# A change to a kernel

A Trainium2 kernel in raw Bass. Each change is traced through the code before it is run; then its result is given, and at the end why.

## The inputs

From the reference program:

~~~python
kernel_name = 'mk_cond_resid_d2_seqx_r8_168db9'
~~~

The reference program's inputs, by name, type and shape:

~~~text
x: float32 [16, 128, 128]
fside_Bx8_0: float32 [16, 8]
condB_sharedgateprob: float32 [16]
itok_B_0_8: int32 [16]
L0_cond_Wg: float32 [8, 128, 512]
L0_cond_Wu: float32 [8, 128, 512]
L0_cond_Wd: float32 [8, 512, 128]
L0_cond_Sg: float32 [128, 512]
L0_cond_Su: float32 [128, 512]
L0_cond_Sd: float32 [512, 128]
L1_cond_W1: float32 [10, 128, 32]
L1_cond_b1: float32 [10, 32]
L1_cond_W2: float32 [10, 32, 128]
L1_cond_b2: float32 [10, 128]
L1_cond_gamma: float32 [10, 128]
L1_cond_beta: float32 [10, 128]
~~~

## The kernel

This version passes the check below. Lines that stand in the diff are not repeated here, as marked.

~~~python
from contextlib import ExitStack
import concourse.bass as bass
from concourse import mybir
P = 128
B, S, D = 16, 128, 128
NE, F = 9, 512
CHUNKS = F // P
TILES = 4
BATCHES = B // TILES
N = BATCHES * S
A = 32
LANGS = 10
LAG = 3
# ... lines 14 to 20 stand in the diff
HIDDEN_RESCALE = H_SCALE / (W_SCALE * X_SCALE)
OUT_RESCALE = 1.0 / (W_SCALE * H_SCALE)
F32 = mybir.dt.float32
F16 = mybir.dt.float16
I32 = mybir.dt.int32
# ... lines 26 to 39 stand in the diff
def build(nc, xT, weights, gates, language, w1, w2b2, b1, affine, out):
    with ExitStack() as ctx:
        def sb(name, shape, dt):
            return ctx.enter_context(nc.sbuf_tensor(name, shape, dt))
        def bank(name):
            return ctx.enter_context(nc.psum_tensor(name, [P, N], F32))
        def sem(name):
            return ctx.enter_context(nc.semaphore(name))
        x_full = sb("x_full", [P, TILES * N], F32)
        x_hi = sb("x_hi", [P, TILES * N], F16)
        x_lo = sb("x_lo", [P, TILES * N], F16)
        gx_hi = sb("gx_hi", [P, GX_SLOTS * N], F16)
        gx_lo = sb("gx_lo", [P, GX_SLOTS * N], F16)
        w_full = sb("w_full", [P, NE * W_COLS], F32)
        w_hi = sb("w_hi", [P, NE * W_COLS], F16)
        w_lo = sb("w_lo", [P, NE * W_COLS], F16)
        warm = sb("warm", [P, F], F16)
        gates_in = sb("gates_in", [P, B * NE], F32)
        rest = sb("rest", [P, B], F32)
        coef = sb("coef", [P, NE * B], F32)
        silu = sb("silu", [P, 2 * N], F32)
        hidden = sb("hidden", [P, 2 * N], F32)
        h_hi = sb("h_hi", [P, CHUNKS * N], F16)
        h_lo = sb("h_lo", [P, CHUNKS * N], F16)
        ident = sb("ident", [P, P], F32)
        ids = sb("ids", [1, B], I32)
        w1_sb = sb("w1_sb", [P, BATCHES * A], F32)
        w2b2_sb = sb("w2b2_sb", [A + 1, BATCHES * D], F32)
        b1_sb = sb("b1_sb", [A, BATCHES], F32)
        affine_sb = sb("affine_sb", [P, B * 2 * D], F32)
        x2T = sb("x2T", [P, N], F32)
        adapt_h = sb("adapt_h", [A + 1, N], F32)
        x2 = sb("x2", [P, N], F32)
        x2_beta = sb("x2_beta", [P, N], F32)
        y = sb("y", [P, N], F32)
        scaled = sb("scaled", [P, N], F32)
        result = sb("result", [P, TILES * N], F32)
        stats = sb("stats", [P, BATCHES * 6], F32)
        mean_sum = sb("mean_sum", [P, BATCHES], F32)
        mean_diff = sb("mean_diff", [P, BATCHES], F32)
        dev_sum = sb("dev_sum", [P, BATCHES], F32)
        between = sb("between", [P, BATCHES], F32)
        mean = sb("mean", [P, BATCHES], F32)
        var_eps = sb("var_eps", [P, BATCHES], F32)
        rstd = sb("rstd", [P, BATCHES], F32)
        minus_half = sb("minus_half", [P, BATCHES], F32)
        gate_ps = [bank("gate_ps0"), bank("gate_ps1")]
        up_ps = [bank("up_ps0"), bank("up_ps1")]
        moe_ps = [bank("moe_ps0"), bank("moe_ps1")]
        adapt_ps = bank("adapt_ps")
# ... lines 90 to 98 stand in the diff
        w0_loaded = [sem(f"w0_loaded{i}") for i in range(3)]
        w_loaded = [sem(f"w_loaded{e}") for e in range(1, NE)]
        adapter_loaded = sem("adapter_loaded")
        affine_loaded = sem("affine_loaded")
        stored = sem("stored")
        warm_ready = sem("warm_ready")
        coef_ready = sem("coef_ready")
        rest_ready = sem("rest_ready")
        x_hi_ready = sem("x_hi_ready")
        x_lo_ready = sem("x_lo_ready")
        x_rest_hi_ready = sem("x_rest_hi_ready")
        x_rest_ready = sem("x_rest_ready")
        w_hi_ready = sem("w_hi_ready")
        w_lo_ready = sem("w_lo_ready")
        gx_hi_ready = sem("gx_hi_ready")
        gx_lo_ready = sem("gx_lo_ready")
        gate_done = sem("gate_done")
        up_done = sem("up_done")
        down_done = sem("down_done")
        silu_ready = sem("silu_ready")
        hidden_ready = sem("hidden_ready")
        h_hi_ready = sem("h_hi_ready")
        h_lo_ready = sem("h_lo_ready")
        ident_zeroed = sem("ident_zeroed")
        consts_ready = sem("consts_ready")
        ones_ready = sem("ones_ready")
        x2T_ready = sem("x2T_ready")
        adapt_done = sem("adapt_done")
        x2_transposed = sem("x2_transposed")
        adapt_h_ready = sem("adapt_h_ready")
        x2_ready = sem("x2_ready")
        back_done = sem("back_done")
        y_ready = sem("y_ready")
        stats_ready = sem("stats_ready")
        halves_ready = sem("halves_ready")
        between_ready = sem("between_ready")
        mean_ready = sem("mean_ready")
        var_eps_ready = sem("var_eps_ready")
        rstd_ready = sem("rstd_ready")
        x2_beta_ready = sem("x2_beta_ready")
        scaled_ready = sem("scaled_ready")
        result_ready = sem("result_ready")
        def cols(tensor, index, width, rows=P):
            return tensor[0:rows, index * width:(index + 1) * width]
        def expert_w(tensor, e, third, f):
# ... lines 144 to 149 stand in the diff
        @block.sync
        def _(sp):
            sp.dma_start(cols(x_full, 0, N), xT[0]).then_inc(x_loaded[0], 16)
            for third in range(2):
                sp.dma_start(cols(w_full, third, F), weights[0, :, third * F:(third + 1) * F]).then_inc(w0_loaded[third], 16)
            sp.dma_start(cols(x_full, 1, N), xT[1]).then_inc(x_loaded[1], 16)
            sp.dma_start(cols(w_full, 2, F), weights[0, :, 2 * F:]).then_inc(w0_loaded[2], 16)
            for e in range(1, NE):
                sp.dma_start(cols(w_full, e, W_COLS), weights[e]).then_inc(w_loaded[e - 1], 16)
                if e in (2, 3):
                    sp.dma_start(cols(x_full, e, N), xT[e]).then_inc(x_loaded[e], 16)
            sp.wait_ge(ids_loaded, 16)
            def load_adapter(t):
                for q in range(BATCHES):
                    lang = sp.value_load(ids[0:1, t * BATCHES + q:t * BATCHES + q + 1], min_val=0, max_val=LANGS - 1)
                    one = bass.ds(lang, 1)
                    sp.dma_start(cols(w1_sb, q, A), w1[one].rearrange("l h a -> (l h) a")).then_inc(adapter_loaded, 16)
                    sp.dma_start(cols(w2b2_sb, q, D, A + 1),
                                 w2b2[one].rearrange("l a h -> (l a) h")).then_inc(adapter_loaded, 16)
                    sp.dma_start(b1_sb[:, q:q + 1], b1[one].rearrange("l a o -> (l a) o")).then_inc(adapter_loaded, 16)
            load_adapter(0)
            for b in range(B):
# ... lines 172 to 251 stand in the diff
            pe.wait_ge(warm_ready, 1)
            for _ in range(WARM_UP):
                nc.tensor.matmul(moe_ps[0][:, :], warm[:, 0:P], warm[:, :], start=True, stop=True)
# ... lines 255 to 294 stand in the diff
            act.dma_start(gates_in[:, :], gates.to_broadcast([P, B * NE])).then_inc(gates_loaded, 16)
            act.dma_start(ids[:, :], language).then_inc(ids_loaded, 16)
            def gated_x_hi(g, q):
                t, e = GROUPS[g]
                batch = t * BATCHES + q
                if t > 0 and e == 0 and q == 0:
                    act.wait_ge(x_loaded[t], 16)
                nc.scalar.activation(gx_part(gx_hi, g, q), cols(x_full, batch, S), ACT.Copy,
                                     scale=coef[:, e * B + batch:e * B + batch + 1]).then_inc(gx_hi_ready, 1)
            def weight_hi(e, third):
                if e == 0:
                    act.wait_ge(w0_loaded[third], 16)
                elif third == 0:
                    act.wait_ge(w_loaded[e - 1], 16)
                nc.scalar.activation(cols(w_hi, 3 * e + third, F), cols(w_full, 3 * e + third, F), ACT.Copy,
                                     scale=W_SCALE).then_inc(w_hi_ready, 1)
            def silu_of(n):
# ... lines 312 to 333 stand in the diff
            act.wait_ge(coef_ready, 1)
            for q in range(BATCHES):
                gated_x_hi(0, q)
            weight_hi(0, 1)
            for n in range(LAST + 1):
                silu_of(n)
                if n == 0:
                    weight_hi(0, 2)
                if n > 0:
                    hidden_hi(n - 1)
                if n in W_AT:
# ... lines 345 to 361 stand in the diff
                t, e = GROUPS[g]
                batch = t * BATCHES + q
                dve.wait_ge(gx_hi_ready, gx_count[g, q])
                nc.vector.scalar_tensor_tensor(out=gx_part(gx_lo, g, q), in0=cols(x_full, batch, S),
                                               scalar=coef[:, e * B + batch:e * B + batch + 1],
                                               in1=gx_part(gx_hi, g, q), op0=ALU.mult,
                                               op1=ALU.subtract).then_inc(gx_lo_ready, 1)
            def weight_lo(e, third):
                dve.wait_ge(w_hi_ready, 3 * e + third + 1)
                nc.vector.scalar_tensor_tensor(out=cols(w_lo, 3 * e + third, F), in0=cols(w_full, 3 * e + third, F),
                                               scalar=W_SCALE, in1=cols(w_hi, 3 * e + third, F), op0=ALU.mult,
                                               op1=ALU.subtract).then_inc(w_lo_ready, 1)
            def hidden_of(n):
                dve.wait_ge(silu_ready, n + 1)
# ... lines 376 to 444 stand in the diff
            nc.vector.tensor_tensor(cols(x_lo, 0, N), cols(x_full, 0, N), cols(x_hi, 0, N),
                                    ALU.subtract).then_inc(x_lo_ready, 1)
            weight_lo(0, 0)
            dve.wait_ge(coef_ready, 1)
            for q in range(BATCHES):
                gated_x_lo(0, q)
# ... lines 451 to 459 stand in the diff
                    hidden_lo(n - 1)
                if n in W_AT:
# ... lines 462 to 485 stand in the diff
            shared_in = gates_in[:, B * (NE - 1):]
            nc.gpsimd.tensor_scalar(rest[:, :], shared_in, -X_SCALE, X_SCALE, ALU.mult,
                                    ALU.add).then_inc(rest_ready, 1)
            nc.gpsimd.tensor_scalar(coef[:, (NE - 1) * B:], shared_in, X_SCALE, None, ALU.mult)
            pool.wait_ge(rest_ready, 1)
            per_expert = coef[:, 0:(NE - 1) * B].rearrange("p (e b) -> p e b", b=B)
            nc.gpsimd.tensor_tensor(per_expert, gates_in[:, 0:B * (NE - 1)].rearrange("p (b e) -> p e b", b=B),
                                    rest[:, :].rearrange("p (o b) -> p o b", o=1).to_broadcast([P, NE - 1, B]),
                                    ALU.mult).then_inc(coef_ready, 1)
            for t in range(1, TILES):
                pool.wait_ge(x_loaded[t], 16)
                nc.gpsimd.tensor_copy(cols(x_hi, t, N), cols(x_full, t, N)).then_inc(x_rest_hi_ready, 1)
                pool.wait_ge(x_rest_hi_ready, t)
                nc.gpsimd.tensor_tensor(cols(x_lo, t, N), cols(x_full, t, N), cols(x_hi, t, N),
                                        ALU.subtract).then_inc(x_rest_ready, 1)
            nc.gpsimd.memset(ident[:, :], 0.0).then_inc(ident_zeroed, 1)
            nc.gpsimd.memset(minus_half[:, :], -0.5).then_inc(ident_zeroed, 1)
            pool.wait_ge(ident_zeroed, 2)
            nc.gpsimd.affine_select(out=ident[:, :], in_=ident[:, :], compare_op=ALU.not_equal, fill=1.0, base=0,
                                    pattern=[[-1, P]], channel_multiplier=1).then_inc(consts_ready, 1)
            affine_v = affine_sb[:, :].rearrange("p (q two h) -> p q two h", two=2, h=D)
# ... lines 507 to 521 stand in the diff
    import concourse.bacc as bacc
    from concourse.bass_utils import run_bass_kernel_spmd
    a = {name: np.asarray(value) for name, value in inputs.items()}
    wg = np.concatenate([a["L0_cond_Wg"], a["L0_cond_Sg"][None]])
    wu = np.concatenate([a["L0_cond_Wu"], a["L0_cond_Su"][None]])
    wd = np.concatenate([a["L0_cond_Wd"], a["L0_cond_Sd"][None]])
    wd = wd.reshape(NE, CHUNKS, P, D).transpose(0, 2, 1, 3).reshape(NE, P, F)
    arrays = {
        "xT": a["x"].reshape(TILES, N, D).transpose(0, 2, 1),
        "weights": np.concatenate([wg, wu, wd], axis=2),
        "gates": np.concatenate([a["fside_Bx8_0"].reshape(1, -1), a["condB_sharedgateprob"].reshape(1, B)], axis=1),
        "language": a["itok_B_0_8"].reshape(1, B),
        "w1": a["L1_cond_W1"],
        "w2b2": np.concatenate([a["L1_cond_W2"], a["L1_cond_b2"][:, None]], axis=1),
        "b1": a["L1_cond_b1"][:, :, None],
        "affine": np.concatenate([a["L1_cond_gamma"], a["L1_cond_beta"]], axis=1),
    }
    nc = bacc.Bacc("TRN2", target_bir_lowering=False, num_devices=1)
    args = []
    for name in list(arrays):
        arrays[name] = np.ascontiguousarray(arrays[name])
        args.append(nc.dram_tensor(name, arrays[name].shape, mybir.dt.from_np(arrays[name].dtype),
                                   kind="ExternalInput").ap())
    out = nc.dram_tensor(_OUT, (TILES, S, BATCHES, D), F32, kind="ExternalOutput").ap()
    build(nc, *args, out)
    done = run_bass_kernel_spmd(nc, [arrays], core_ids=[0])
    return done.results[0][_OUT].transpose(0, 2, 1, 3).reshape(B, S, D)
~~~

## The check

Each version is built for the chip and then run in the instruction-level simulator with its race detector on. The run must end, and the outputs must be finite and agree with the reference within bounds. A version can fail by a data race, a semaphore race, a deadlock, NaN or inf, wrong values, a read of memory that it has not written, or a refusal by the build. The simulator fills memory that was never written with NaN and refuses most reads of bytes that still belong to an earlier tile.

## Change 1, to the kernel above

~~~diff
--- before.py
+++ after.py
@@ -14,7 +14,9 @@
 LN_EPS = 1e-5
 WARM_UP = 9
 W_COLS = 3 * F
-GX_SLOTS = 3
+GX_SLOTS = 4
+HALF = N // 2
+SPLIT = 3
 W_SCALE = 64.0
 X_SCALE = 8.0
 H_SCALE = 32.0
@@ -26,14 +28,26 @@
 ALU = mybir.AluOpType
 ACT = mybir.ActivationFunctionType
 GROUPS = [(t, e) for e in range(NE) for t in (0, 1)] + [(2, e) for e in range(NE)] + [(3, e) for e in range(NE)]
-STEPS = [(t, e, f) for t, e in GROUPS for f in range(CHUNKS)]
+WHOLE = [(t, e, f, 0, N) for t, e in GROUPS[:len(GROUPS) - SPLIT] for f in range(CHUNKS)]
+HALVES = [(TILES - 1, e, f, at, HALF) for at in (0, HALF) for e in range(NE - SPLIT, NE) for f in range(CHUNKS)]
+STEPS = WHOLE + HALVES
 LAST = len(STEPS) - 1
-DOWN_STEP = {t: max(n for n, (u, _, _) in enumerate(STEPS) if u == t) + LAG for t in range(TILES)}
-JOB_AT = [DOWN_STEP[0] + 1, DOWN_STEP[0] + 21, DOWN_STEP[2] + 1]
+def group_of(n):
+    return GROUPS.index(STEPS[n][:2])
+def down_step(t, at):
+    return max(n for n, s in enumerate(STEPS) if s[0] == t and s[3] <= at < s[3] + s[4]) + LAG
+JOBS = [(0, 0, BATCHES, down_step(0, 0) + 1), (1, 0, BATCHES, down_step(0, 0) + 21),
+        (2, 0, BATCHES, down_step(2, 0) + 1), (TILES - 1, 0, BATCHES // 2, down_step(TILES - 1, 0) + 1)]
+TAIL = (TILES - 1, BATCHES // 2, BATCHES // 2)
+def back_at(j):
+    return 4 if JOBS[j][2] == BATCHES else 3
+BEFORE = [sum(job[2] for job in JOBS[:j]) for j in range(len(JOBS) + 1)]
 GX_AT = {}
 for g in range(2, len(GROUPS)):
     for q in range(BATCHES):
-        GX_AT.setdefault(max(CHUNKS * (g - 1) - 1 + q, 0), []).append((g, q))
+        ahead = g - (len(GROUPS) - SPLIT - 1)
+        at = len(WHOLE) - 10 + 10 * (ahead * BATCHES + q) // 16 if ahead >= 0 else CHUNKS * (g - 1) - 1 + q
+        GX_AT.setdefault(max(at, 0), []).append((g, q))
 GX_AT[1] = [(1, 0), (1, 1)]
 GX_AT[2] = [(1, 2), (1, 3)]
 W_AT = {2 * CHUNKS * e + s: (e + 1, third) for e in range(NE - 1) for third, s in enumerate((2, 4, 6))}
@@ -90,9 +104,10 @@
         x2_ps = bank("x2_ps")
         back_ps = adapt_ps
         last_tile = TILES - 1
-        last_moe_ps = moe_ps[last_tile % 2]
-        tail_in_ps = [adapt_ps, moe_ps[0], x2_ps, last_moe_ps]
-        tail_y_ps = gate_ps + up_ps
+        last_moe_ps = moe_ps[0]
+        tail_in_ps = [adapt_ps, moe_ps[1]]
+        tail_x2_ps = [x2_ps, gate_ps[1]]
+        tail_y_ps = [gate_ps[0], up_ps[0]]
         gates_loaded = sem("gates_loaded")
         ids_loaded = sem("ids_loaded")
         x_loaded = [sem(f"x_loaded{t}") for t in range(TILES)]
@@ -144,6 +159,12 @@
             return cols(tensor, (e * 3 + third) * CHUNKS + f, P)
         def gx_part(tensor, g, q):
             return cols(tensor, (g % GX_SLOTS) * BATCHES + q, S)
+        def moe_bank(t, at):
+            return moe_ps[0] if at > 0 else moe_ps[t % 2]
+        def h_slot(tensor, n):
+            return tensor[:, n % CHUNKS * N:n % CHUNKS * N + STEPS[n][4]]
+        def pair_slot(tensor, n):
+            return tensor[:, n % 2 * N:n % 2 * N + STEPS[n][4]]
         gx_order = [(0, q) for q in range(BATCHES)] + [gq for n in sorted(GX_AT) for gq in GX_AT[n]]
         gx_count = {gq: i + 1 for i, gq in enumerate(gx_order)}
         block = ctx.enter_context(nc.Block())
@@ -172,80 +193,89 @@
                 lang = sp.value_load(ids[0:1, b:b + 1], min_val=0, max_val=LANGS - 1)
                 sp.dma_start(cols(affine_sb, b, 2 * D),
                              affine[bass.ds(lang, 1)].to_broadcast([P, 2 * D])).then_inc(affine_loaded, 16)
-            for t in range(TILES - 1):
-                sp.wait_ge(back_done, t + 1)
-                load_adapter(t + 1)
-                sp.wait_ge(result_ready, BATCHES * (t + 1))
-                sp.dma_start(out[t].rearrange("s b h -> s (b h)"), cols(result, t, N)).then_inc(stored, 16)
-            sp.wait_ge(result_ready, BATCHES * last_tile + BATCHES // 2)
-            sp.dma_start(out[last_tile, :, 0:BATCHES // 2].rearrange("s b h -> s (b h)"),
-                         cols(result, 2 * last_tile, N // 2)).then_inc(stored, 16)
-            sp.wait_ge(stored, 16 * (TILES - 1 + 2))
+            for j, (t, first, count, _) in enumerate(JOBS):
+                if t < last_tile:
+                    sp.wait_ge(back_done, j + 1)
+                    load_adapter(t + 1)
+                sp.wait_ge(result_ready, BEFORE[j + 1])
+                sp.dma_start(out[t, :, first:first + count].rearrange("s b h -> s (b h)"),
+                             result[:, t * N + first * S:t * N + (first + count) * S]).then_inc(stored, 16)
+            sp.wait_ge(result_ready, B - 1)
+            sp.dma_start(out[last_tile, :, BATCHES - 2], cols(result, B - 2, S)).then_inc(stored, 16)
+            sp.wait_ge(stored, 16 * (len(JOBS) + 2))
         @block.tensor
         def _(pe):
             def gate(n):
-                t, e, f = STEPS[n]
-                hi, lo, psum = expert_w(w_hi, e, 0, f), expert_w(w_lo, e, 0, f), gate_ps[n % 2][:, :]
+                t, e, f, at, width = STEPS[n]
+                hi, lo, psum = expert_w(w_hi, e, 0, f), expert_w(w_lo, e, 0, f), gate_ps[n % 2][:, 0:width]
+                x_at = slice(t * N + at, t * N + at + width)
                 if f == 0 and t == 0:
                     pe.wait_ge(w_hi_ready, 3 * e + 1)
                 if n > 1:
                     pe.wait_ge(silu_ready, n - 1)
                 if n == 0:
                     pe.wait_ge(x_hi_ready, 1)
-                nc.tensor.matmul(psum, hi, cols(x_hi, t, N), start=True, stop=False)
+                nc.tensor.matmul(psum, hi, x_hi[:, x_at], start=True, stop=False)
                 if n == 0:
                     pe.wait_ge(x_lo_ready, 1)
-                nc.tensor.matmul(psum, hi, cols(x_lo, t, N), start=False, stop=False)
+                nc.tensor.matmul(psum, hi, x_lo[:, x_at], start=False, stop=False)
                 if f == 0 and t == 0:
                     pe.wait_ge(w_lo_ready, 3 * e + 1)
-                nc.tensor.matmul(psum, lo, cols(x_hi, t, N), start=False, stop=True).then_inc(gate_done, 1)
+                nc.tensor.matmul(psum, lo, x_hi[:, x_at], start=False, stop=True).then_inc(gate_done, 1)
             def up(n):
-                t, e, f = STEPS[n]
-                g = n // CHUNKS
-                hi, lo, psum = expert_w(w_hi, e, 1, f), expert_w(w_lo, e, 1, f), up_ps[n % 2][:, :]
+                t, e, f, at, width = STEPS[n]
+                g = group_of(n)
+                hi, lo, psum = expert_w(w_hi, e, 1, f), expert_w(w_lo, e, 1, f), up_ps[n % 2][:, 0:width]
+                gx_at = slice(g % GX_SLOTS * N + at, g % GX_SLOTS * N + at + width)
                 if f == 0 and t == 0:
                     pe.wait_ge(w_hi_ready, 3 * e + 2)
                 if f == 0:
                     pe.wait_ge(gx_hi_ready, gx_count[g, BATCHES - 1])
                 if n > 1:
                     pe.wait_ge(hidden_ready, n - 1)
-                nc.tensor.matmul(psum, hi, cols(gx_hi, g % GX_SLOTS, N), start=True, stop=False)
+                nc.tensor.matmul(psum, hi, gx_hi[:, gx_at], start=True, stop=False)
                 if f == 0:
                     pe.wait_ge(gx_lo_ready, gx_count[g, BATCHES - 1])
-                nc.tensor.matmul(psum, hi, cols(gx_lo, g % GX_SLOTS, N), start=False, stop=False)
+                nc.tensor.matmul(psum, hi, gx_lo[:, gx_at], start=False, stop=False)
                 if f == 0 and t == 0:
                     pe.wait_ge(w_lo_ready, 3 * e + 2)
-                nc.tensor.matmul(psum, lo, cols(gx_hi, g % GX_SLOTS, N), start=False, stop=True).then_inc(up_done, 1)
+                nc.tensor.matmul(psum, lo, gx_hi[:, gx_at], start=False, stop=True).then_inc(up_done, 1)
             def down(n):
-                t, e, f = STEPS[n]
-                hi, lo, psum = expert_w(w_hi, e, 2, f), expert_w(w_lo, e, 2, f), moe_ps[t % 2][:, :]
+                t, e, f, at, width = STEPS[n]
+                hi, lo, psum = expert_w(w_hi, e, 2, f), expert_w(w_lo, e, 2, f), moe_bank(t, at)[:, at:at + width]
+                hi_slot, lo_slot = h_slot(h_hi, n), h_slot(h_lo, n)
                 if f == 0 and t == 0:
                     pe.wait_ge(w_lo_ready, 3 * e + 3)
                 if f == 0 and e == 0 and t > 1:
                     pe.wait_ge(x2T_ready, t - 1)
-                start, stop = e == 0 and f == 0, e == NE - 1 and f == CHUNKS - 1
+                if f == 0 and at > 0:
+                    pe.wait_ge(x2T_ready, 3)
+                start = f == 0 and e == (NE - SPLIT if at > 0 else 0)
+                stop = e == NE - 1 and f == CHUNKS - 1
                 pe.wait_ge(h_hi_ready, n + 1)
-                nc.tensor.matmul(psum, hi, cols(h_hi, f, N), start=start, stop=False)
-                nc.tensor.matmul(psum, lo, cols(h_hi, f, N), start=False, stop=False)
+                nc.tensor.matmul(psum, hi, hi_slot, start=start, stop=False)
+                nc.tensor.matmul(psum, lo, hi_slot, start=False, stop=False)
                 pe.wait_ge(h_lo_ready, n + 1)
-                nc.tensor.matmul(psum, hi, cols(h_lo, f, N), start=False, stop=stop).then_inc(down_done, 1)
-            def adapter_in(t):
-                pe.wait_ge(x2T_ready, t + 1)
+                nc.tensor.matmul(psum, hi, lo_slot, start=False, stop=stop).then_inc(down_done, 1)
+            def adapter_in(j):
+                t, first, count, _ = JOBS[j]
+                pe.wait_ge(x2T_ready, j + 1)
                 pe.wait_ge(adapter_loaded, 16 * 3 * BATCHES * (t + 1))
-                if t > 0:
-                    pe.wait_ge(y_ready, BATCHES * t)
-                    pe.wait_ge(x2_ready, t)
-                for q in range(BATCHES):
+                if j > 0:
+                    pe.wait_ge(y_ready, BEFORE[j])
+                    pe.wait_ge(x2_ready, j)
+                for q in range(first, first + count):
                     last = nc.tensor.matmul(cols(adapt_ps, q, S, A), cols(w1_sb, q, A), cols(x2T, q, S),
                                             start=True, stop=True)
                 last.then_inc(adapt_done, 1)
                 pe.wait_ge(consts_ready, 1)
-                for q in range(BATCHES):
+                for q in range(first, first + count):
                     last = nc.tensor.transpose(cols(x2_ps, q, S), cols(x2T, q, S), ident[:, :])
                 last.then_inc(x2_transposed, 1)
-            def adapter_back(t):
-                pe.wait_ge(adapt_h_ready, BATCHES * (t + 1))
-                for q in range(BATCHES):
+            def adapter_back(j):
+                _, first, count, _ = JOBS[j]
+                pe.wait_ge(adapt_h_ready, BEFORE[j + 1])
+                for q in range(first, first + count):
                     last = nc.tensor.matmul(cols(back_ps, q, S), cols(adapt_h, q, S, A + 1),
                                             cols(w2b2_sb, q, D, A + 1), start=True, stop=True)
                 last.then_inc(back_done, 1)
@@ -255,40 +285,34 @@
             gate(0)
             gate(1)
             for n in range(LAST + 1):
-                t, e, f = STEPS[n]
-                if f == 0 and n < 2 * CHUNKS * NE and t == 1 and e == 0 or f == 0 and n >= 2 * CHUNKS * NE and e == 0:
+                t, e, f, _, _ = STEPS[n]
+                if t > 0 and e == 0 and f == 0:
                     pe.wait_ge(x_rest_ready, t)
                 if n > 1:
                     gate(n)
                 up(n)
                 if n >= LAG:
                     down(n - LAG)
-                for job, at in enumerate(JOB_AT):
+                for j, (_, _, _, at) in enumerate(JOBS):
                     if n == at + 1:
-                        adapter_in(job)
-                    if n == at + 4:
-                        adapter_back(job)
+                        adapter_in(j)
+                    if n == at + back_at(j):
+                        adapter_back(j)
             for n in range(LAST + 1 - LAG, LAST + 1):
                 down(n)
-            pe.wait_ge(adapter_loaded, 16 * 3 * BATCHES * TILES)
-            for q in range(BATCHES):
-                pe.wait_ge(x2T_ready, last_tile + q + 1)
-                nc.tensor.matmul(tail_in_ps[q][0:A, 0:S], cols(w1_sb, q, A), cols(x2T, q, S),
+            _, first, count = TAIL
+            pe.wait_ge(y_ready, BEFORE[-1])
+            for i, q in enumerate(range(first, first + count)):
+                pe.wait_ge(x2T_ready, len(JOBS) + i + 1)
+                nc.tensor.matmul(tail_in_ps[i][0:A, 0:S], cols(w1_sb, q, A), cols(x2T, q, S),
                                  start=True, stop=True).then_inc(adapt_done, 1)
-            for q in range(BATCHES):
-                nc.tensor.matmul(tail_y_ps[q][:, 0:D], cols(x2T, q, S), ident[:, :], start=True, stop=False,
+                nc.tensor.transpose(tail_x2_ps[i][:, 0:D], cols(x2T, q, S), ident[:, :]).then_inc(x2_transposed, 1)
+            for i, q in enumerate(range(first, first + count)):
+                nc.tensor.matmul(tail_y_ps[i][:, 0:D], cols(x2T, q, S), ident[:, :], start=True, stop=False,
                                  is_transpose=True)
-                pe.wait_ge(adapt_h_ready, BATCHES * last_tile + q + 1)
-                nc.tensor.matmul(tail_y_ps[q][:, 0:D], cols(adapt_h, q, S, A + 1), cols(w2b2_sb, q, D, A + 1),
+                pe.wait_ge(adapt_h_ready, BEFORE[-1] + i + 1)
+                nc.tensor.matmul(tail_y_ps[i][:, 0:D], cols(adapt_h, q, S, A + 1), cols(w2b2_sb, q, D, A + 1),
                                  start=False, stop=True).then_inc(back_done, 1)
-            pe.wait_ge(affine_loaded, 16 * B)
-            for q in range(BATCHES):
-                beta = slice((last_tile * BATCHES + q) * 2 * D + D, (last_tile * BATCHES + q + 1) * 2 * D)
-                nc.tensor.matmul(cols(x2_ps, q, S), cols(x2T, q, S), ident[:, :], start=True, stop=False,
-                                 is_transpose=True)
-                last = nc.tensor.matmul(cols(x2_ps, q, S), adapt_h[A:A + 1, q * S:(q + 1) * S],
-                                        affine_sb[A:A + 1, beta], start=False, stop=True)
-            last.then_inc(x2_transposed, 1)
         @block.scalar
         def _(act):
             nc.scalar.preload_act_table(ACT.Silu)
@@ -312,22 +336,24 @@
                 act.wait_ge(gate_done, n + 1)
                 if n > 1:
                     act.wait_ge(hidden_ready, n - 1)
-                nc.scalar.activation(cols(silu, n % 2, N), gate_ps[n % 2][:, :], ACT.Silu,
+                nc.scalar.activation(pair_slot(silu, n), gate_ps[n % 2][:, 0:STEPS[n][4]], ACT.Silu,
                                      scale=1.0 / W_SCALE).then_inc(silu_ready, 1)
             def hidden_hi(n):
                 act.wait_ge(hidden_ready, n + 1)
-                nc.scalar.activation(cols(h_hi, n % CHUNKS, N), cols(hidden, n % 2, N), ACT.Copy).then_inc(h_hi_ready, 1)
-            def adapter_relu(t):
-                act.wait_ge(adapt_done, t + 1)
+                nc.scalar.activation(h_slot(h_hi, n), pair_slot(hidden, n), ACT.Copy).then_inc(h_hi_ready, 1)
+            def adapter_relu(j):
+                t, first, count, _ = JOBS[j]
+                act.wait_ge(adapt_done, j + 1)
                 act.wait_ge(adapter_loaded, 16 * 3 * BATCHES * (t + 1))
-                for q in range(BATCHES):
+                for q in range(first, first + count):
                     nc.scalar.activation(cols(adapt_h, q, S, A), cols(adapt_ps, q, S, A), ACT.Relu,
                                          bias=b1_sb[:, q:q + 1]).then_inc(adapt_h_ready, 1)
-                act.wait_ge(x2_transposed, t + 1)
-                if t > 0:
-                    act.wait_ge(x2_beta_ready, t)
-                    act.wait_ge(y_ready, BATCHES * t)
-                nc.scalar.activation(x2[:, :], x2_ps[:, :], ACT.Copy).then_inc(x2_ready, 1)
+                act.wait_ge(x2_transposed, j + 1)
+                if j > 0:
+                    act.wait_ge(x2_beta_ready, j)
+                    act.wait_ge(y_ready, BEFORE[j])
+                part = slice(first * S, (first + count) * S)
+                nc.scalar.activation(x2[:, part], x2_ps[:, part], ACT.Copy).then_inc(x2_ready, 1)
             act.wait_ge(x_loaded[0], 16)
             nc.scalar.activation(cols(x_hi, 0, N), cols(x_full, 0, N), ACT.Copy).then_inc(x_hi_ready, 1)
             weight_hi(0, 0)
@@ -345,17 +371,17 @@
                     weight_hi(*W_AT[n])
                 for g, q in GX_AT.get(n, ()):
                     gated_x_hi(g, q)
-                for job, at in enumerate(JOB_AT):
+                for j, (_, _, _, at) in enumerate(JOBS):
                     if n == at + 2:
-                        adapter_relu(job)
+                        adapter_relu(j)
             hidden_hi(LAST)
-            for q in range(BATCHES):
-                act.wait_ge(adapt_done, last_tile + q + 1)
-                nc.scalar.activation(cols(adapt_h, q, S, A), tail_in_ps[q][0:A, 0:S], ACT.Relu,
+            _, first, count = TAIL
+            for i, q in enumerate(range(first, first + count)):
+                act.wait_ge(adapt_done, len(JOBS) + i + 1)
+                nc.scalar.activation(cols(adapt_h, q, S, A), tail_in_ps[i][0:A, 0:S], ACT.Relu,
                                      bias=b1_sb[:, q:q + 1]).then_inc(adapt_h_ready, 1)
-            act.wait_ge(result_ready, BATCHES * TILES)
-            act.dma_start(out[last_tile, :, BATCHES // 2:].rearrange("s b h -> s (b h)"),
-                          cols(result, 2 * TILES - 1, N // 2)).then_inc(stored, 16)
+            act.wait_ge(result_ready, B)
+            act.dma_start(out[last_tile, :, BATCHES - 1], cols(result, B - 1, S)).then_inc(stored, 16)
         @block.vector
         def _(dve):
             def gated_x_lo(g, q):
@@ -376,69 +402,75 @@
                 if n > 1:
                     dve.wait_ge(h_lo_ready, n - 1)
                 dve.wait_ge(up_done, n + 1)
-                nc.vector.scalar_tensor_tensor(out=cols(hidden, n % 2, N), in0=cols(silu, n % 2, N),
-                                               scalar=HIDDEN_RESCALE, in1=up_ps[n % 2][:, :], op0=ALU.mult,
+                nc.vector.scalar_tensor_tensor(out=pair_slot(hidden, n), in0=pair_slot(silu, n),
+                                               scalar=HIDDEN_RESCALE, in1=up_ps[n % 2][:, 0:STEPS[n][4]], op0=ALU.mult,
                                                op1=ALU.mult).then_inc(hidden_ready, 1)
             def hidden_lo(n):
                 dve.wait_ge(h_hi_ready, n + 1)
-                nc.vector.tensor_tensor(cols(h_lo, n % CHUNKS, N), cols(hidden, n % 2, N), cols(h_hi, n % CHUNKS, N),
-                                        ALU.subtract).then_inc(h_lo_ready, 1)
-            def moe_out(t):
-                dve.wait_ge(down_done, DOWN_STEP[t] - LAG + 1)
-                if t > 0:
-                    dve.wait_ge(x2_transposed, t)
+                nc.vector.tensor_tensor(h_slot(h_lo, n), pair_slot(hidden, n), h_slot(h_hi, n), ALU.subtract).then_inc(h_lo_ready, 1)
+            def moe_out(j):
+                t, first, count, _ = JOBS[j]
+                dve.wait_ge(down_done, down_step(t, first * S) - LAG + 1)
+                if j > 0:
+                    dve.wait_ge(x2_transposed, j)
                 nc.vector.scalar_tensor_tensor(out=x2T[:, :], in0=moe_ps[t % 2][:, :], scalar=OUT_RESCALE,
                                                in1=cols(x_full, t, N), op0=ALU.mult,
                                                op1=ALU.add).then_inc(x2T_ready, 1)
-            def norm_stats(t, q):
-                done = t * BATCHES + q + 1
-                if q == 0:
-                    dve.wait_ge(back_done, t + 1)
-                    dve.wait_ge(x2_ready, t + 1)
+            def norm_stats(j, i):
+                q = JOBS[j][1] + i
+                if i == 0:
+                    dve.wait_ge(back_done, j + 1)
+                    dve.wait_ge(x2_ready, j + 1)
                 nc.vector.tensor_tensor(cols(y, q, D), cols(back_ps, q, D), cols(x2, q, D),
                                         ALU.add).then_inc(y_ready, 1)
-                dve.wait_ge(y_ready, done)
+                dve.wait_ge(y_ready, BEFORE[j] + i + 1)
                 nc.vector.bn_stats(cols(stats, q, 6), cols(y, q, D)).then_inc(stats_ready, 1)
-            def norm_moments(t):
+            def norm_moments(j, first, count):
+                part = slice(first, first + count)
                 half = stats[:, :].rearrange("p (q s) -> p q s", s=6)
-                mean_even, dev_even, mean_odd, dev_odd = half[:, :, 1], half[:, :, 2], half[:, :, 4], half[:, :, 5]
-                dve.wait_ge(stats_ready, BATCHES * (t + 1))
-                nc.vector.tensor_tensor(mean_sum[:, :], mean_even, mean_odd, ALU.add).then_inc(halves_ready, 1)
-                nc.vector.tensor_tensor(mean_diff[:, :], mean_even, mean_odd, ALU.subtract).then_inc(halves_ready, 1)
-                nc.vector.scalar_tensor_tensor(out=dev_sum[:, :], in0=dev_even, scalar=D * LN_EPS, in1=dev_odd,
+                mean_even, dev_even = half[:, part, 1], half[:, part, 2]
+                mean_odd, dev_odd = half[:, part, 4], half[:, part, 5]
+                dve.wait_ge(stats_ready, BEFORE[j] + count)
+                nc.vector.tensor_tensor(mean_sum[:, part], mean_even, mean_odd, ALU.add).then_inc(halves_ready, 1)
+                nc.vector.tensor_tensor(mean_diff[:, part], mean_even, mean_odd, ALU.subtract).then_inc(halves_ready, 1)
+                nc.vector.scalar_tensor_tensor(out=dev_sum[:, part], in0=dev_even, scalar=D * LN_EPS, in1=dev_odd,
                                                op0=ALU.add, op1=ALU.add).then_inc(halves_ready, 1)
-                dve.wait_ge(halves_ready, 3 * (t + 1))
-                nc.vector.tensor_scalar(mean[:, :], mean_sum[:, :], 0.5, None, ALU.mult).then_inc(mean_ready, 1)
-                nc.vector.scalar_tensor_tensor(out=between[:, :], in0=mean_diff[:, :], scalar=0.25,
-                                               in1=mean_diff[:, :], op0=ALU.mult,
+                dve.wait_ge(halves_ready, 3 * (j + 1))
+                nc.vector.tensor_scalar(mean[:, part], mean_sum[:, part], 0.5, None, ALU.mult).then_inc(mean_ready, 1)
+                nc.vector.scalar_tensor_tensor(out=between[:, part], in0=mean_diff[:, part], scalar=0.25,
+                                               in1=mean_diff[:, part], op0=ALU.mult,
                                                op1=ALU.mult).then_inc(between_ready, 1)
-                dve.wait_ge(between_ready, t + 1)
-                nc.vector.scalar_tensor_tensor(out=var_eps[:, :], in0=dev_sum[:, :], scalar=1.0 / D,
-                                               in1=between[:, :], op0=ALU.mult,
+                dve.wait_ge(between_ready, j + 1)
+                nc.vector.scalar_tensor_tensor(out=var_eps[:, part], in0=dev_sum[:, part], scalar=1.0 / D,
+                                               in1=between[:, part], op0=ALU.mult,
                                                op1=ALU.add).then_inc(var_eps_ready, 1)
             def norm_scaled(t, q, y_q):
                 gamma = cols(affine_sb, 2 * (t * BATCHES + q), D)
                 nc.vector.scalar_tensor_tensor(out=cols(scaled, q, D), in0=y_q, scalar=mean[:, q:q + 1], in1=gamma,
                                                op0=ALU.subtract, op1=ALU.mult).then_inc(scaled_ready, 1)
-            def norm_result(t, q, x2_beta_q):
-                dve.wait_ge(rstd_ready, t + 1)
-                dve.wait_ge(scaled_ready, t * BATCHES + q + 1)
+            def norm_result(j, t, q, done):
+                dve.wait_ge(rstd_ready, j + 1)
+                dve.wait_ge(scaled_ready, done)
                 nc.vector.scalar_tensor_tensor(out=cols(result, t * BATCHES + q, D), in0=cols(scaled, q, D),
-                                               scalar=rstd[:, q:q + 1], in1=x2_beta_q,
+                                               scalar=rstd[:, q:q + 1], in1=cols(x2_beta, q, D),
                                                op0=ALU.mult, op1=ALU.add).then_inc(result_ready, 1)
-            def norm_out(t, q):
+            def norm_out(j, i):
+                t, first, _, _ = JOBS[j]
                 dve.wait_ge(affine_loaded, 16 * B)
-                dve.wait_ge(mean_ready, t + 1)
-                norm_scaled(t, q, cols(y, q, D))
-                dve.wait_ge(x2_beta_ready, t + 1)
-                norm_result(t, q, cols(x2_beta, q, D))
-            def job_part(t, at):
-                if 5 <= at < 9:
-                    norm_stats(t, at - 5)
-                if at == 9:
-                    norm_moments(t)
-                if 11 <= at < 15:
-                    norm_out(t, at - 11)
+                dve.wait_ge(mean_ready, j + 1)
+                norm_scaled(t, first + i, cols(y, first + i, D))
+                dve.wait_ge(x2_beta_ready, j + 1)
+                norm_result(j, t, first + i, BEFORE[j] + i + 1)
+            def job_part(j, since):
+                _, first, count, _ = JOBS[j]
+                stats_at = back_at(j) + 1
+                if 0 <= since - stats_at < count:
+                    norm_stats(j, since - stats_at)
+                if since == stats_at + count:
+                    norm_moments(j, first, count)
+                for i in range(count):
+                    if since == stats_at + count + 2 + (i if count == BATCHES else 0):
+                        norm_out(j, i)
             nc.vector.memset(warm[:, :], 0.0).then_inc(warm_ready, 1)
             nc.vector.memset(adapt_h[A:A + 1, :], 1.0).then_inc(ones_ready, 1)
             dve.wait_ge(x_hi_ready, 1)
@@ -451,9 +483,9 @@
             weight_lo(0, 1)
             for n in range(LAST + 1):
                 hidden_of(n)
-                for job, at in enumerate(JOB_AT):
+                for j, (_, _, _, at) in enumerate(JOBS):
                     if n == at:
-                        moe_out(job)
+                        moe_out(j)
                 if n == 0:
                     weight_lo(0, 2)
                 if n > 0:
@@ -462,24 +494,31 @@
                     weight_lo(*W_AT[n])
                 for g, q in GX_AT.get(n, ()):
                     gated_x_lo(g, q)
-                for job, at in enumerate(JOB_AT):
-                    job_part(job, n - at)
+                for j, (_, _, _, at) in enumerate(JOBS):
+                    job_part(j, n - at)
             hidden_lo(LAST)
+            t, first, count = TAIL
+            j = len(JOBS)
             dve.wait_ge(down_done, LAST + 1)
-            for q in range(BATCHES):
+            dve.wait_ge(x2T_ready, j)
+            for q in range(first, first + count):
                 nc.vector.scalar_tensor_tensor(out=cols(x2T, q, S), in0=cols(last_moe_ps, q, S), scalar=OUT_RESCALE,
-                                               in1=cols(x_full, last_tile * BATCHES + q, S), op0=ALU.mult,
+                                               in1=cols(x2T, q, S), op0=ALU.mult,
                                                op1=ALU.add).then_inc(x2T_ready, 1)
-            for q in range(BATCHES):
-                dve.wait_ge(back_done, last_tile + q + 1)
-                nc.vector.bn_stats(cols(stats, q, 6), tail_y_ps[q][:, 0:D]).then_inc(stats_ready, 1)
-            norm_moments(last_tile)
-            dve.wait_ge(mean_ready, TILES)
-            for q in range(BATCHES):
-                norm_scaled(last_tile, q, tail_y_ps[q][:, 0:D])
-            dve.wait_ge(x2_transposed, TILES)
-            for q in range(BATCHES):
-                norm_result(last_tile, q, cols(x2_ps, q, D))
+            for i, q in enumerate(range(first, first + count)):
+                dve.wait_ge(x2_transposed, j + i + 1)
+                nc.vector.tensor_tensor(cols(x2_beta, q, D), tail_x2_ps[i][:, 0:D],
+                                        cols(affine_sb, 2 * (t * BATCHES + q) + 1, D), ALU.add).then_inc(x2_beta_ready, 1)
+            for i, q in enumerate(range(first, first + count)):
+                dve.wait_ge(back_done, j + i + 1)
+                nc.vector.bn_stats(cols(stats, q, 6), tail_y_ps[i][:, 0:D]).then_inc(stats_ready, 1)
+            norm_moments(j, first, count)
+            dve.wait_ge(mean_ready, j + 1)
+            for i, q in enumerate(range(first, first + count)):
+                norm_scaled(t, q, tail_y_ps[i][:, 0:D])
+            dve.wait_ge(x2_beta_ready, j + count)
+            for i, q in enumerate(range(first, first + count)):
+                norm_result(j, t, q, BEFORE[j] + i + 1)
         @block.gpsimd
         def _(pool):
             pool.wait_ge(gates_loaded, 16)
@@ -507,15 +546,18 @@
             x2_v = x2[:, :].rearrange("p (q h) -> p q h", h=D)
             x2_beta_v = x2_beta[:, :].rearrange("p (q h) -> p q h", h=D)
             pool.wait_ge(affine_loaded, 16 * B)
-            for t in range(TILES):
-                if t < last_tile:
-                    pool.wait_ge(x2_ready, t + 1)
-                    if t > 0:
-                        pool.wait_ge(result_ready, BATCHES * t)
-                    beta = affine_v[:, t * BATCHES:(t + 1) * BATCHES, 1]
-                    nc.gpsimd.tensor_tensor(x2_beta_v, x2_v, beta, ALU.add).then_inc(x2_beta_ready, 1)
-                pool.wait_ge(var_eps_ready, t + 1)
-                nc.gpsimd.tensor_tensor(rstd[:, :], var_eps[:, :], minus_half[:, :], ALU.pow).then_inc(rstd_ready, 1)
+            for j, (t, first, count) in enumerate([job[:3] for job in JOBS] + [TAIL]):
+                if j < len(JOBS):
+                    part = slice(first, first + count)
+                    pool.wait_ge(x2_ready, j + 1)
+                    if j > 0:
+                        pool.wait_ge(result_ready, BEFORE[j])
+                    beta = affine_v[:, t * BATCHES + first:t * BATCHES + first + count, 1]
+                    nc.gpsimd.tensor_tensor(x2_beta_v[:, part], x2_v[:, part], beta, ALU.add).then_inc(x2_beta_ready, 1)
+                part = slice(first, first + count)
+                pool.wait_ge(var_eps_ready, j + 1)
+                nc.gpsimd.tensor_tensor(rstd[:, part], var_eps[:, part], minus_half[:, part],
+                                        ALU.pow).then_inc(rstd_ready, 1)
 _OUT = "out_dram"
 def kernel(**inputs):
     import numpy as np
~~~

### Trace

1. Hunks in order.
 - Constants: GX_SLOTS 3→4, HALF=256, SPLIT=3.
 - STEPS become (t,e,f,at,width); JOBS, TAIL and BEFORE are new, and GX_AT gets a new formula for `at`.
 - Banks: last_moe_ps becomes moe_ps[0]; tail banks are reassigned.
 - Helpers: moe_bank, h_slot, pair_slot.
 - sync: per-job adapter loads and stores.
 - PE: sliced gate/up/down, adapter by job, new tail.
 - ACT: sliced silu/hidden_hi/relu, tail relu, last store.
 - DVE: moe_out, norms by job, tail adding into x2T.
 - Pool: beta and rstd per job.

2. Numbers. GROUPS has 18+9+9=36 entries. WHOLE is 33 groups × 4 = 132 steps (0..131). HALVES is 2×3×4=24, at=0 on 132..143 and at=256 on 144..155. LAST=155. down_step(0,0): the last t=0 step is group 16 (steps 64..67), so 67+3=70. down_step(2,0): group 26 ends at 107, giving 110. down_step(3,0): the last s[0]=3 step covering column 0 is 143, giving 146. JOBS start at 71, 91, 111, 147. BEFORE=[0,4,8,12,14]. t=1 ends at step 71, so 91 is after its downs.

3. GX_AT. ahead=g-32. For g=32..35, at=122+10*(4*ahead+q)//16: g=32 q0..3 gives 122,122,123,123; g=33 gives 124,125,125,126; g=34 gives 127,127,128,128; g=35 gives 129,130,130,131. g=31 has at=119..122. g=2 has at 3..6. Does key 122 order g=31 q=3 first? g ascends in the loop, so yes. The overwrite of GX_AT[1], [2] loses nothing, since keys begin at 3.

4. Does gx slot reuse have a guard? gated_x_hi has no slot wait. Group 32 goes to slot 0, last used by group 28 (steps 112..115). ACT at step 122 has waited hidden_ready and gate_done of 122; hidden_of(n) waits up_done n+1, and hidden_hi(121) waited hidden_ready 122, hence up_done 122. Closed. Group 33 slot 1: group 29 (116..119), written from 124, fine. Group 34 slot 2: group 30 (120..123), written at n=127 after hidden 126. Group 35 slot 3: group 31 (124..127), first written at n=129 after hidden_hi(128), so up 128 is done. DVE's gx_lo writes at the same n follow hidden_of(n), so they are safe; the earlier gx_lo read of gx_hi of the old group must precede ACT's overwrite. DVE issued gx_lo(28) around n=107..110, before hidden_of(121); up's f==0 wait on gx_lo_ready proves completion. Early: g=4 overwrites slot 0 at n=11, after group 0 ended at step 3. Closed.

5. Is the gx hi/lo semaphore order right? gx_count follows sorted(GX_AT), and both engines use it. up(n) at f=0 for step 144 is group 33 again, already satisfied. For step 132 (group 33), count includes n=126. The waits at 124 (group 31) need GX_AT[122], and 128 (group 32) needs n=123. ACT at n=123 needs hidden 122, which needs up 122; up(124) is queued after gate(124), no cycle. Closed.

6. Does group_of handle HALVES? STEPS[n][:2]=(3,6) → index 33. f==0 and t==0 weight waits do not arise for t=3; all weights were waited at t=0. GROUPS has g==n//4 for whole steps. Good.

7. h_slot: n%CHUNKS equals f since each expert has 4 steps. Does a slot reuse wait on down? hidden_hi(n) writes slot n%4, read by down(n-4). ACT: the printed hidden_hi waits only hidden_ready n+1. hidden_of(n) waits up_done n+1; PE issues up(n) after down(n-1-3)=down(n-4), and matmuls complete in program order as the Trainium skill states for TensorE. Closed. Adapter jobs do not alter this. pair_slot widths: at step 132 hidden slot 0 half is written while step 130's whole was read by hidden_lo(130): hidden_of waits h_lo_ready n-1=131. Closed.

8. moe banks. t=3 whole part and first half go to moe_ps[1] (3%2=1), columns 0..511, then 0..255. Second half goes to moe_ps[0][:,256:512] with start at e=6,f=0. Job 3 moe_out waits down_done down_step(3,0)-3+1=144, i.e. down 143. It reads all moe_ps[1], x2T = all·scale + x. For columns 256.. this holds experts 0..5 plus x; the tail adds moe_ps[0] columns 256.. (experts 6..8). Sum correct. moe_ps[1] start: t=3,e=0,f=0 waits x2T_ready 2 (t=1 evacuated). moe_ps[0] start at step 144 waits x2T_ready 3 (t=2 evacuated). start clears the bank bits; nobody else has a group there. stop=True is only at e=8,f=3. On moe_ps[1] columns 256.. the last whole step carries no stop: down(131) has e=5, stop False. The halves with at=0 write columns 0..255 and stop at down(143). Is the read of columns 256..511, last written without a stop, refused? The skill says last_mm has no observable effect on hardware and that a synchronised read of a partial sum mid-group is allowed. Bank conflict: at moe_out for job 3 PE is on moe_ps[0]. Closed.

9. Do the downs run far enough? down(143) issues in iteration 146; moe_out at n=147 on DVE needs it. DVE at n=147 did hidden_of(147), needing up(147), issued after down(143). Fine. Down(144) at iteration 147 waits x2T_ready 3, long done at 111.

10. Job 3. adapter_in at n=148: x2T_ready 4; adapter_loaded 16·12·4=768, loaded on back_done 3. y_ready BEFORE[3]=12, x2_ready 3: met. q=0,1 into adapt_ps, x2_ps. adapter_relu at n=149, adapter_back at n=150. PE's back at 150 waits adapt_h_ready 14, ACT at n=149 produces it after silu_of(149), which needs gate 149: issued. hidden_hi(148) needs up(148), issued before adapter_in in iteration 148. No cycle.
 norm_stats: stats_at=4, at n=151,152; moments n=153; norm_out at since=8, n=155, both. 155 is LAST, included. back_done: DVE at 151 waits back issued at PE 150, fine. x2_ready 4 from ACT at 149: ACT waits x2_beta_ready 3, y_ready 12; fine. norm_out waits x2_beta_ready 4: pool waits result_ready 12 and x2_ready 4. rstd_ready 4: pool follows var_eps 4. Good. For whole jobs: stats_at 5..8, moments 9, out 11..14, as before.

11. Counts: mean_ready j+1, halves 3(j+1), between j+1: five moments in all, j=4 last. stats_ready BEFORE[j]+count: 14, then 16. scaled_ready, BEFORE[j]+i+1. norm_scaled in the tail: scaled columns 2,3 previously read by job 2's results, same queue DVE; result_ready waited? Pool waited result_ready before x2_beta; DVE's x2_beta_ready wait at job 3 gives result_ready 12. Fine.

12. WAR on stats, mean_sum columns 2,3: last read in job 2, with var_eps_ready→rstd_ready waited. mean columns read by scaled, waited by result. Good. var_eps columns 2,3 read by pool job 2 rstd, waited.

13. Tail. DVE waits down_done 156, x2T_ready 4. It rewrites x2T q=2,3 in place. Who else reads those columns? Job 2's adapter_in read them, but job 3's moe_out waited x2_transposed 3; job 3 reads only columns 0,1. x2T_ready 5, 6. PE: wait y_ready 14, x2T_ready 5, matmul to adapt_ps; back_ps of job 3 was read by y adds (14). tail_in_ps[1]=moe_ps[1]: evacuated by job 3 (x2T_ready ≥4). tail_x2_ps[0]=x2_ps: read by ACT job 3 x2 copy; y_ready 14 follows x2_ready 4. gate_ps[1]: last read silu(155); down(155) waits h_hi_ready 156, which implies silu. gate_ps[0]: silu 154, same. up_ps[0]: hidden 154, same.
 Bank conflicts: x2_ps is written by PE i=0 while ACT is done; DVE reads tail_x2 after x2_transposed 5, 6. Do PE writes to x2_ps follow? No. adapt_ps read by ACT at adapt_done 5; PE writes elsewhere. moe_ps[0] columns 3 read by DVE while PE writes adapt_ps: different banks. tail_y start with transpose is followed by an accumulating matmul with start=False: fp32 transpose sets the bits, as in the former tail.

14. adapt_h columns 2,3 written by ACT in the tail: job 2's back read them, and ACT ordering via adapt_done 5, PE in order. x2_beta columns 2,3 written by DVE in the tail: last writer pool job 2, last reader job 2 result; DVE waited x2_beta_ready 4, before which pool waited result_ready 12. But is pool's job 3 write x2_beta columns 0,1 only: yes. x2_beta_ready values: DVE waits x2_beta_ready j+count=6; increments pool 4, DVE 2. Could a wait be met by mixed increments? norm_out(job 3) waited 4 before the DVE increments, so pool's four are all in. Pool's TAIL pass skips beta. Closed.
 affine_sb read by DVE: affine_loaded waited in norm_out. y_ready remains 14 at the tail, and no later wait needs more.

15. Mixed semaphores elsewhere: result stores. SP: job 3 result_ready 14; then result_ready 15; ACT waits 16. stored total: 4 jobs + 2 = 6, 96. load_adapter after back_done j+1; b1_sb is read by relu before back (adapt_h_ready). back_done 1..3. w1_sb closed by same. For t=3 tail reuses the same adapter. ACT's dma_start waits result_ready 16 from DVE. Correct slice: out[3,:,2], cols(result,14,128); out[3,:,3], 15.

16. PE x_rest_ready: t>0, e==0, f==0 hits (1,0),(2,0),(3,0): values 1,2,3. But gate(1)... same steps as before. gate(n) at start runs before? The wait precedes gate(n). gx for t=1 is read from x_full: act waits x_loaded. DVE waits gx_hi_ready. Closed.

17. Two-input legality: DVE tail beta add reads one PSUM and one SBUF; moe adds likewise; norm_stats adds PSUM+SBUF. norm_moments slices [P,2] strided are SBUF. Pool uses SBUF only. Space: gx grows 2×1 KiB; total about 13 KiB + weights 9·1536·8=108 KiB, x_full 8+8, gx 8, result 8, affine 16, small ones: near 190 KiB.
 In KiB: x_full 8, x_hi/lo 8, gx 8 (4·512·2·2=8), w_full 54, w_hi/lo 54, warm 1, silu 4, hidden 4, h 8, ident .5, w1 .5, w2b2 2, affine 16, x2T..scaled six at 2=12, result 8, small about 2. Sum 190, under 208.

18. Weighing. Every new wait reached by hand is satisfied, and the bank and slot handoffs close. The riskiest access is the in-place x2T rebuild from moe_ps[0], which `dve.wait_ge(x2T_ready, j)` with down_done 156 covers, and the read of moe_ps[1] columns 256.., last written without a stop. The forecast is that it passes.

Verdict before the run: it passes the check (chance of passing: 77 in 100).

### Result

The version passed the check. It also gave the right result on a Trainium2 chip.

## Why change 1 passed

A near version failed with a data race:

~~~text
PsumBankConflict: PSUM bank conflict (core 0): DVE READ(x2_ps) and the earlier PE WRITE(x2_ps) both use PSUM bank 7, partitions 0-31, and nothing orders them: the earlier instruction is PE instruction #1459 and engine DVE is only synchronized with PE instructions through #1457.
Prior Instruction I-2929 :  PE Matmult out=[dt.float32@x2_ps_set+384:[[512, 128], [1, 128]]] in=[dt.float32@ident_set:[[128, 128], [1, 128]], dt.float32@x2T_set+384:[[512, 128], [1, 128]]] start_tensor_calc=True stop_tensor_calc=True is_transpose=True tile_size=(128, 128) tile_position=(0, 0)  update:S[x2_transposed]++1
[cut]
~~~

From that version to this one (the hunks that bear on the fault; 3 others are left out):

~~~diff
--- before.py
+++ after.py
@@ -105,4 +107,5 @@
         last_moe_ps = moe_ps[0]
         tail_in_ps = [adapt_ps, moe_ps[1]]
+        tail_x2_ps = [x2_ps, gate_ps[1]]
         tail_y_ps = [gate_ps[0], up_ps[0]]
         gates_loaded = sem("gates_loaded")
@@ -304,5 +307,5 @@
                 nc.tensor.matmul(tail_in_ps[i][0:A, 0:S], cols(w1_sb, q, A), cols(x2T, q, S),
                                  start=True, stop=True).then_inc(adapt_done, 1)
-                nc.tensor.transpose(cols(x2_ps, q, S), cols(x2T, q, S), ident[:, :]).then_inc(x2_transposed, 1)
+                nc.tensor.transpose(tail_x2_ps[i][:, 0:D], cols(x2T, q, S), ident[:, :]).then_inc(x2_transposed, 1)
             for i, q in enumerate(range(first, first + count)):
                 nc.tensor.matmul(tail_y_ps[i][:, 0:D], cols(x2T, q, S), ident[:, :], start=True, stop=False,
@@ -503,5 +508,5 @@
             for i, q in enumerate(range(first, first + count)):
                 dve.wait_ge(x2_transposed, j + i + 1)
-                nc.vector.tensor_tensor(cols(x2_beta, q, D), cols(x2_ps, q, D),
+                nc.vector.tensor_tensor(cols(x2_beta, q, D), tail_x2_ps[i][:, 0:D],
                                         cols(affine_sb, 2 * (t * BATCHES + q) + 1, D), ALU.add).then_inc(x2_beta_ready, 1)
             for i, q in enumerate(range(first, first + count)):
~~~

The place most easily broken is the tail on tile 3, where PE transposes batch 2, raises x2_transposed, then transposes batch 3 while DVE already reads the first.

In the near version both went to `cols(x2_ps, q, S)`. DVE's `dve.wait_ge(x2_transposed, j + i + 1)` asks for 5 on its first trip, which covers the batch 2 transpose only. The batch 3 transpose writes other columns of the same bank. The message names it: PE writes x2_ps at offset 384, which is 3 × 128, and a DVE read of x2_ps has no order against it, since DVE is synchronized only through #1457 and the write is #1459. The reading instruction is not printed; likely it is the first tail addition into x2_beta.

The deciding rule is bank-level, from the message and the PSUM page: two engines on one bank and quadrant need an order, even at disjoint columns.

`tail_x2_ps = [x2_ps, gate_ps[1]]` gives each transpose its own bank, so the wait for 5 covers x2_ps and the wait for 6 covers gate_ps[1]. The next PE writes go to gate_ps[0] and up_ps[0]. gate_ps[1] is free: step 155's SiLU read precedes h_hi_ready 156, which down(155) waits for. Earlier x2_ps readers are covered by `pe.wait_ge(y_ready, BEFORE[-1])`.

The trace in hindsight. Step 13 decided it: it asks whether PE writes to x2_ps follow the tail transpose and finds none, because the second goes to gate_ps[1]. That is what the printed hunks change from the near version, although step 18 ranked the x2T rebuild and the moe_ps[1] read as riskier.



The passing run settles the open point of step 8: reading moe_ps[1] columns 256 to 511 after down(143), which writes columns 0 to 255 of the same bank with stop=True, is accepted by the checker, and the chip run gave the right result. It also bears out step 10, where job 3's norm_out falls on step 155, the last trip.

To carry over. When a tail splits per-batch PE writes and lets another engine read each as it finishes, check that every later PE write goes to a different PSUM bank or quadrant or is ordered against that read; disjoint columns in one bank and quadrant do not suffice.
